# A change to a kernel

A Trainium2 kernel in raw Bass. Each change is traced through the code before it is run; then its result is given, and at the end why.

## The inputs

From the reference program:

~~~python
kernel_name = 'mk_macaron_d1_jaxref_r4_d1dc18'
~~~

The reference program's inputs, by name, type and shape:

~~~text
L0_attn_x: float32 [16, 512, 256]
L0_attn_Wq: float32 [256, 256]
L0_attn_bq: float32 [256]
L0_attn_Wk: float32 [256, 256]
L0_attn_bk: float32 [256]
L0_attn_Wv: float32 [256, 256]
L0_attn_bv: float32 [256]
L0_attn_Wo: float32 [256, 256]
L0_attn_bo: float32 [256]
L0_ffn_sim_matrix: float32 [256, 16]
L0_ffn_gates: float32 [16]
L0_ffn_q_proj: float32 [16, 256, 64]
L0_ffn_k_proj: float32 [16, 256, 64]
L0_ffn_v_proj: float32 [16, 256, 64]
L0_ffn_o_proj: float32 [16, 64, 256]
~~~

## The kernel

This version passes the check below. Parts that the changes do not touch are left out, as marked.

~~~python
from contextlib import ExitStack
import concourse.bass as bass
from concourse import mybir
F32 = mybir.dt.float32
BF16 = mybir.dt.bfloat16
ALU = mybir.AluOpType
ACT = mybir.ActivationFunctionType
ds = bass.ds
P = 128
NB, T, D = 16, 512, 256
KC = D // P
TPB = T // P
TILES = NB * TPB
H, HD = 16, D // 16
HG = 4
GROUPS = H // HG
E, ED = 16, 64
QKV = 3 * ED
TOPK = 31
ROUNDS = (TOPK + 7) // 8
LAST = TOPK - 8 * (ROUNDS - 1) - 1
TH = 8 * (ROUNDS - 1) + LAST
PASSES = 2 * ROUNDS - 1
GANG = 8
LIGHT = (1, 3, 5,)
FOUND = 8 * (ROUNDS - 1)
ORDER = [(p, i, k) for p in range(GANG // 2) for k in range(PASSES) for i in range(2) if k < PASSES - 2 or 2 * p + i not in LIGHT]
STEEP = 2.0 ** 80
LOWER = 2.0 ** 40
STEEPER = 2.0 ** 110
MASKED = -1.0e30
BIG = 3.0e38
CTXW = HG * (HD + 1)
SPAN = 64
UNITS, PAIRS, QUADS = SPAN, SPAN // 2, SPAN // 4
TILE = SPAN // TPB
RING = 16
HALF = RING // 2
RINGX = 7
FIRST, LOOP, FINAL = -2, (2, 13), 17
TURN = 2
SC, EV, TOP, OUTS, GAP, TR, PTE, PV, CT, CTT, CTX = 2, 3, 4, 10, 11, 16, 17, 18, 19, 20, 21
LOW, LCOPY, LTOP, LPICK, LTH = 6, 6, 8, 9, 10
AT = {
    "a": {k: v - 2 * TILE for k, v in {
        "ctx_rec": 69, "ctx_norm": 71, "ctxT": 72, "x": 74, "x_mean": 75, "x_sq": 76, "x_rstd": 77, "h": 78,
        "hT": 79, "h_rinv": 79, "lg": 81, "shift": 82, "top": 83, "pair": 84, "repl": 85, "gate": 87,
        "gate_exp": 88, "gate_em": 89, "gate_sum": 90, "rw": 91, "rwT": 92, "rw_st": 93, "hs": 96, "qkv": 104,
        "qkT": 105, "sc": 107, "sc_max": 107, "sc_nmax": 109, "sc_exp": 110, "sc_rec": 111, "sc_norm": 112,
        "pT": 114, "rb2": 110, "attT": 116, "mix": 117, "y": 119, "out": 120,
    }.items()},
    "b": {k: v - SPAN for k, v in {
        "x_ld": -51, "x_sum": -48, "x_mean": -47, "x_sq": -46, "x_rstd": -45, "h": -44, "hT": -43, "h_rinv": -43,
        "lg": -41, "shift": -40, "top": -39, "pair": -38, "repl": -37, "gate": -34, "gate_exp": -33,
        "gate_em": -32, "gate_sum": -31, "rw": -30, "rwT": -29, "rw_st": -28, "hs": -24, "qkv": -16, "qkT": -15,
        "sc": -14, "sc_max": -13, "sc_nmax": -11, "sc_exp": -10, "sc_rec": -9, "sc_norm": -8, "pT": -6,
        "rb2": -10, "attT": -4, "mix": -3, "y": 0, "y_mean": 2, "y_sq": 3, "y_rstd": 4, "y_norm": 5, "xn": 8,
    }.items()},
}
PROJ = {"Q0": 57 - SPAN, "K0": 59 - SPAN, "V0": 61 - SPAN, "V1": 62 - SPAN, "Q1": 68 - SPAN, "K1": 70 - SPAN}
VMOVE = 7
FILLS = {
    "a": {k: (AT["a"][k], TILE, TILES) for k in ("ctxT", "x", "hT", "lg", "rwT", "qkT", "sc", "pT", "attT", "y")},
    "b": {k: (AT["b"][k], TILE, TILES) for k in ("hT", "lg", "rwT", "qkT", "sc", "pT", "attT", "y", "xn")}
    | {k: (s, SPAN, NB) for k, s in PROJ.items()},
}
CHUNKS = {(n, c): (AT[n]["hs"] + 2 * c, TILE, TILES) for n in "ab" for c in range(4)}
GROUPED = {n: (AT[n]["qkv"], TILE, TILES) for n in "ab"}
MIXES = {n: (AT[n]["mix"], TILE, TILES) for n in "ab"}
class Window:
    def __init__(self, v, lo, hi, turn=1, ahead=0):
        self.v, self.lo, self.hi, self.turn, self.ahead = v, lo, hi, turn, ahead
    def count(self, k, c):
        return self.v * (self.turn * k) + (self.ahead * k + c) if k else c
def due(w, j, slot, period, total):
    if (j - slot) % period:
        return None
    k, c = SPAN // period, (j - slot) // period
    lo, hi = k * w.lo + c, k * w.hi + c
    if hi < 0 or lo >= total:
        return None
    assert 0 <= lo and hi < total
    return w.count(k, c), c
SOON = {"SC": {0: -4, 1: 1, 2: 7, 3: 10}, "EV": {0: -3, 1: 2, 2: 8, 3: 11},
        "TOP": {0: -3, 1: -2, 2: 2, 3: 4, 4: 8, 5: 10, 6: 13, 7: 15}}
def soon(w, j, key, slot, period, total):
    k = SPAN // period
    if w.lo == w.hi:
        for n, at in SOON[key].items():
            if w.lo * SPAN + j == at:
                return n, n - k * w.lo
    at = due(w, j, slot, period, total)
    return None if at and w.lo == w.hi and at[0] in SOON[key] else at
def earlier(w, j, events):
    k_all = c_all = 0
    for slot, period, total in events:
        k, c = SPAN // period, -((slot - j) // period)
        lo, hi = k * w.lo + c, k * w.hi + c
        if hi <= 0:
            continue
        if lo >= total:
            c_all += total
        elif w.lo == w.hi:
            c_all += min(max(lo, 0), total)
        else:
            assert 0 <= lo and hi <= total
            k_all, c_all = k_all + k, c_all + c
    return w.count(k_all, c_all)
def passed(w, c, k):
    p, i = c % GANG // 2, c % 2
    return w.count(SPAN // GANG * len(ORDER), c // GANG * len(ORDER) + ORDER.index((p, i, k)) + 1)
def light(w, j, slot):
    for k, u in enumerate(LIGHT):
        if at := due(w, j, slot + u // 2 * 2, GANG, SPAN // GANG * NB):
            n, c = at
            return n * len(LIGHT) + k, c * len(LIGHT) + k, GANG * c + u
    return None
def fill(n, w, j):
    return earlier(w, j, FILLS[n].values())
def build(nc, x, wqk, bqk, wv, bv, wo, bo, sim, gates, wf, wof, out):
    with ExitStack() as ctx:
        def sb(name, *shape, dtype=F32):
            return ctx.enter_context(nc.sbuf_tensor(name, list(shape), dtype))
        def bank(name):
            return ctx.enter_context(nc.psum_tensor(name, [P, 512], F32))
        def sem(name):
            return ctx.enter_context(nc.semaphore(name))
# ... lines 128 to 150 left out
        QT = sb("QT", P, 2, 2, T)
        KT = sb("KT", P, 2, T)
        V = sb("V", P, TPB, H, 2 * HD)
        Vst = sb("Vst", P, TPB, D)
        S = sb("S", P, RING, T)
        W = sb("W", P, 2, T)
        M8 = sb("M8", P, RING, 8 * ROUNDS)
        OUT = sb("OUT", P, HALF, T, dtype=BF16)
        LM = sb("LM", P, 2, T, dtype=BF16)
        XL = sb("XL", P, 2, T)
# ... lines 161 to 173 left out
        ctxT = sb("ctxT", P, KC, P)
        x1r = sb("x1r", P, RINGX * D)
        RB = sb("RB", P, 2, 4, P)
        HS = sb("HS", P, 2, 4, KC, P)
# ... lines 178 to 180 left out
        xn = sb("xn", P, D)
        smy, mny, vsy, vey, rstdy, nmry = (sb(n, P, 1) for n in ("smy", "mny", "vsy", "vey", "rstdy", "nmry"))
        class Job:
            def __init__(self, n):
                self.n = n
                self.at = AT[n]
                self.x = sb(f"x_{n}", P, TPB, D)
                self.h = sb(f"h_{n}", P, D)
                self.junk = sb(f"junk_{n}", P, D)
                self.hT = sb(f"hT_{n}", P, 2, KC * P)
                self.Lr, self.L, self.R, self.fb, self.fb2, self.pos, self.mk, self.RL, self.eg, self.em, self.rw = (
                    sb(f"{k}_{n}", P, E) for k in ("Lr", "L", "R", "fb", "fb2", "pos", "mk", "RL", "eg", "em", "rw"))
                self.v8 = sb(f"v8_{n}", P, 8)
                self.mr8 = sb(f"mr8_{n}", P, 8)
                (self.sm, self.mn, self.vs, self.ve, self.rstd, self.nmr, self.ss, self.sg, self.rinv, self.na,
                 self.nv, self.gs, self.rgs, self.mxr, self.nm, self.rs, self.rrs) = (
                    sb(f"{k}_{n}", P, 1) for k in ("sm", "mn", "vs", "ve", "rstd", "nmr", "ss", "sg", "rinv", "na",
                                                   "nv", "gs", "rgs", "mxr", "nm", "rs", "rrs"))
                self.rwT = sb(f"rwT_{n}", E, P)
                self.qk = sb(f"qk_{n}", P, 2 * ED)
                self.v = sb(f"v_{n}", P, TPB, 2, ED)
                self.qT = sb(f"qT_{n}", ED, P)
                self.kT = sb(f"kT_{n}", ED, T)
                self.Sr = sb(f"Sr_{n}", P, T)
                self.PTf = sb(f"PTf_{n}", P, T)
                self.attT = sb(f"attT_{n}", P, P)
                self.rows = nc.dram_tensor(f"rows_{n}", (2, E, P), F32, kind="Internal").ap()
                self.F = bank(f"pF{n}")
                self.sem = {k: sem(f"{k}_{n}") for k in (
                    "full", "read", "x_in", "x_sum", "x_mean", "x_sq", "x_eps", "x_rstd", "x_bias", "h_norm", "h_sq",
                    "h_guard", "h_rinv", "shift", "top", "pair", "repl", "gate", "gate_exp", "gate_em", "gate_sum",
                    "gate_rec", "rw", "rw_st", "sc_max", "sc_nmax", "sc_exp", "sc_rec", "sc_norm")}
# ... lines 213 to 221 left out
        LD_ATT = 5 * GROUPS + 4
# ... lines 223 to 234 left out
        s_hs, s_qk, s_qr, s_rb2, s_mix, s_yd = (sem(n) for n in ("s_hs", "s_qk", "s_qr", "s_rb2", "s_mix", "s_yd"))
        block = ctx.enter_context(nc.Block())
        def wait(eng, s, v):
            if not isinstance(v, int) or v > 0:
                eng.wait_ge(s, v)
        def held(eng, s, v):
            wait(eng, s, v)
            eng.sem_inc(s_passed[eng.engine], 1)
        def emit(eng, slot):
            for i in range(FIRST, LOOP[0]):
                for j in range(SPAN):
                    slot(Window(i, i, i), j)
            with eng.Fori(LOOP[0] // TURN, (LOOP[1] + 1) // TURN) as i:
                for a in range(TURN):
                    for j in range(SPAN):
                        slot(Window(i, LOOP[0] + a, LOOP[1] + 1 - TURN + a, TURN, a), j)
            for i in range(LOOP[1] + 1, FINAL + 1):
                for j in range(SPAN):
                    slot(Window(i, i, i), j)
        def tile(J, key, w, j, ahead=0):
            return due(w, j + ahead, J.at[key], TILE, TILES) if key in J.at else None
        def chunk_no(w, j):
            return earlier(w, j, CHUNKS.values())
        def at_proj(key, w, j):
            return due(w, j, PROJ[key], SPAN, NB)
        def at_end(J, key, t):
            if not isinstance(t, int) or key in ("x_rstd", "h_rinv", "y_rstd"):
                return False
            if J.n == "b":
                return t < TPB
            return t >= TILES - (3 if key in ("hs", "sc_nmax", "sc_rec", "mix") else 2)
        def power(eng, ns, src, v1, v2, op1, op2, guarded, out, exponent, guard_ready, out_ready, t):
            ops = (op1,) if op2 is None else (op1, op2)
            ns.tensor_scalar(guarded[:], src[:], v1, v2, *ops).then_inc(guard_ready, 1)
            eng.wait_ge(guard_ready, t + 1)
            ns.tensor_tensor(out[:], guarded[:], exponent[:, 0:1], ALU.pow).then_inc(out_ready, 1)
        def inverse(ends, out, of):
            if ends:
                return nc.vector.reciprocal(out[:], of[:])
            return nc.gpsimd.tensor_tensor(out[:], of[:], minus_one[:, 0:1], ALU.pow)
        def layer(eng, ns, J, w, j, ends):
            q = J.sem
            def mine(key, ahead=0):
                at = tile(J, key, w, j, ahead)
                return at if at and at_end(J, key, at[0]) == ends else None
            if at := mine("ctx_norm"):
                t, c = at
                eng.wait_ge(q["ctx_rec"], t + 1)
                src = ctxr[:, c % 2, :, :].rearrange("p g (h e) -> p g h e", h=HG)
                ns.tensor_tensor(ctxn[:], src[:, :, :, 0:HD],
                                        crec[:].unsqueeze(3).broadcast_to([P, GROUPS, HG, HD]), ALU.mult
                                        ).then_inc(q["ctx_norm"], 1)
            if at := mine("x_mean"):
                t, c = at
                if J.n == "b":
                    held(eng, q["x_sum"], t + 1)
                else:
                    held(eng, q["read"], fill("a", w, j + J.at["x"] - J.at["x_mean"]) + 1)
                ns.tensor_scalar(J.mn[:], J.sm[:], -1.0 / D, None, ALU.mult).then_inc(q["x_mean"], 1)
            if at := mine("x_rstd"):
                t, c = at
                held(eng, q["x_sq"], t + 1)
                power(eng, ns, J.vs, 1.0 / D, 1e-5, ALU.mult, ALU.add, J.ve, J.rstd, minus_half, q["x_eps"], q["x_rstd"], t)
                held(eng, q["x_rstd"], t + 1)
                ns.tensor_scalar(J.nmr[:], J.mn[:], J.rstd[:], None, ALU.mult).then_inc(q["x_bias"], 1)
            if at := mine("h_rinv"):
                t, c = at
                held(eng, q["h_sq"], t + 1)
                power(eng, ns, J.ss, 1e-24, None, ALU.max, None, J.sg, J.rinv, minus_half, q["h_guard"], q["h_rinv"], t)
            if at := mine("shift"):
                t, c = at
                eng.wait_ge(q["read"], fill(J.n, w, j + J.at["lg"] - J.at["shift"]) + 1)
                ns.tensor_tensor(J.L[:], J.Lr[:], sig[:], ALU.subtract).then_inc(q["shift"], 1)
            if at := mine("pair"):
                t, c = at
                held(eng, q["top"], t + 1)
                ns.tensor_copy(J.mr8[:, 0:2], J.v8[:, 0:2]).then_inc(q["pair"], 1)
            if at := mine("gate"):
                t, c = at
                g = q["gate"]
                if ends:
                    wait(eng, g, 7 * t)
                eng.wait_ge(q["repl"], t + 1)
                ns.tensor_tensor(J.fb[:], J.R[:], J.L[:], ALU.subtract).then_inc(g, 1)
                ns.tensor_scalar(J.na[:], J.v8[:, 0:1], 0.0, None, ALU.is_le).then_inc(g, 1)
                ns.tensor_scalar(J.pos[:], J.L[:], 0.0, None, ALU.is_gt).then_inc(g, 1)
                ns.tensor_scalar(J.RL[:], J.L[:], 0.0, None, ALU.max).then_inc(g, 1)
                ns.tensor_scalar(J.nv[:], J.v8[:, 0:1], 0.0, -1.0, ALU.max, ALU.mult).then_inc(g, 1)
                held(eng, g, 7 * t + 5)
# ... lines 324 to 326 left out
            if at := mine("gate_em"):
                t, c = at
                eng.wait_ge(q["gate_exp"], t + 1)
                ns.tensor_tensor(J.em[:], J.eg[:], J.mk[:], ALU.mult).then_inc(q["gate_em"], 1)
            if at := mine("rw"):
                t, c = at
                held(eng, q["gate_sum"], t + 1)
                inverse(ends, J.rgs, J.gs).then_inc(q["gate_rec"], 1)
                held(eng, q["gate_rec"], t + 1)
                ns.tensor_scalar(J.rw[:], J.em[:], J.rgs[:], None, ALU.mult).then_inc(q["rw"], 1)
            for k in range(4):
                if at := mine("hs", -2 * k):
                    t, c = at
                    m = chunk_no(w, j)
                    chunks = [ev for key, ev in CHUNKS.items() if key[1] % 2 == k % 2]
                    eng.wait_ge(s_rb[k % 2], 16 * earlier(w, j, chunks) + 16)
                    wait(eng, s_qk, m - 1)
                    if ends or isinstance(m, int) and m == 4 * TPB:
                        wait(eng, s_hs, m)
                    ns.tensor_tensor(
                        HS[:, k % 2, :, :, :],
                        J.hT[:, c % 2, :].rearrange("p (k t) -> p k t", k=KC).unsqueeze(1).broadcast_to([P, 4, KC, P]),
                        RB[:, k % 2, :, :].unsqueeze(2).broadcast_to([P, 4, KC, P]), ALU.mult).then_inc(s_hs, 1)
            if at := mine("sc_nmax"):
                t, c = at
                held(eng, q["sc_max"], t + 1)
                ns.tensor_scalar(J.nm[:], J.mxr[:], -ED ** -0.5, None, ALU.mult).then_inc(q["sc_nmax"], 1)
            if at := mine("sc_rec"):
                t, c = at
                held(eng, q["sc_exp"], t + 1)
                inverse(ends, J.rrs, J.rs).then_inc(q["sc_rec"], 1)
            if at := mine("mix"):
                t, c = at
                n = earlier(w, j, MIXES.values())
                eng.wait_ge(q["read"], fill(J.n, w, j + J.at["attT"] - J.at["mix"]) + 1)
                eng.wait_ge(s_rb2, 32 * n + 32)
                wait(eng, s_yd, n)
                ns.tensor_tensor(mixT[:], J.attT[:].unsqueeze(1).broadcast_to([P, 8, P]), RB2[:], ALU.mult
                                        ).then_inc(s_mix, 1)
            if at := mine("y_mean"):
                t, c = at
                held(eng, q["read"], fill("b", w, j + J.at["y"] - J.at["y_mean"]) + 1)
                ns.tensor_scalar(mny[:], smy[:], -1.0 / D, None, ALU.mult).then_inc(q["y_mean"], 1)
            if at := mine("y_rstd"):
                t, c = at
                held(eng, q["y_sq"], t + 1)
                power(eng, ns, vsy, 1.0 / D, 1e-5, ALU.mult, ALU.add, vey, rstdy, minus_half, q["y_eps"], q["y_rstd"], t)
                held(eng, q["y_rstd"], t + 1)
                ns.tensor_scalar(nmry[:], mny[:], rstdy[:], None, ALU.mult).then_inc(q["y_bias"], 1)
        x_t = x.rearrange("b (n p) d -> (b n) p d", p=P)
        out_t = out.rearrange("b (n p) d -> (b n) p d", p=P)
        @block.sync
        def _(sp):
# ... lines 380 to 406 left out
            def ffn(J, w, j):
# ... lines 408 to 413 left out
                        sp.dma_start(J.x[:, c % TPB, :], x_t[ds(t, 1)].rearrange("a p d -> (a p) d")).then_inc(q["x_in"], 16)
                if at := tile(J, "rw_st", w, j):
                    t, c = at
                    held(sp, q["read"], fill(J.n, w, j + J.at["rwT"] - J.at["rw_st"]) + 1)
                    if not (isinstance(t, int) and t < 2):
                        held(sp, s_mix, earlier(w, j + J.at["mix"] - J.at["rw_st"] - 2 * TILE, MIXES.values()) + 1)
                    sp.dma_start(J.rows[c % 2], J.rwT[:]).then_inc(q["rw_st"], 16)
                for k in range(4):
                    if at := tile(J, "hs", w, j, 3 - 2 * k):
                        t, c = at
                        held(sp, q["rw_st"], 16 * t + 16)
                        held(sp, s_hs, chunk_no(w, j + 3) - 1)
# ... lines 426 to 430 left out
                if at := tile(J, "rb2", w, j):
                    t, c = at
                    held(sp, q["rw_st"], 16 * t + 16)
                    held(sp, s_mix, earlier(w, j, MIXES.values()))
                    pairs = J.rows[c % 2].rearrange("(c o) t -> o c t", o=2)
                    for o in range(2):
                        sp.dma_start(RB2[o * ED:(o + 1) * ED, :, :], pairs[o].partition_broadcast(ED)
                                     ).then_inc(s_rb2, 16)
                if at := tile(J, "out", w, j):
                    t, c = at
                    held(sp, q["read"], fill("a", w, j + J.at["y"] - J.at["out"]) + 1)
                    sp.dma_start(out_t[ds(t, 1)].rearrange("a p d -> (a p) d"), y[:]).then_inc(q["out_st"], 16)
            def slot(w, j):
                for n in "ab":
                    ffn(jobs[n], w, j)
            emit(sp, slot)
            sp.wait_ge(jobs["a"].sem["out_st"], 16 * TILES)
        @block.tensor
        def _(pe):
# ... lines 450 to 458 left out
            def turn_bias():
                pe.wait_ge(s_ld_wo, 64)
                for c in range(KC):
                    nc.tensor.matmul(pO[0:1, 0:D], bv_col[:, c:c + 1], wo_sb[:, c, :], start=c == 0, stop=False)
                nc.tensor.matmul(pO[0:1, 0:D], ones[0:1, 0:1], bo_row[:, 0, :], start=False, stop=True).then_inc(s_bop, 1)
            def ffn(J, w, j):
                q, F = J.sem, J.F
                n = fill(J.n, w, j)
                if at := tile(J, "ctxT", w, j):
# ... lines 468 to 484 left out
                if at := tile(J, "hT", w, j):
# ... lines 486 to 491 left out
                if at := tile(J, "lg", w, j):
# ... lines 493 to 498 left out
                if at := tile(J, "rwT", w, j):
                    t, c = at
                    wait(pe, q["read"], n)
                    pe.wait_ge(q["rw"], t + 1)
                    nc.tensor.transpose(F[0:E, 0:P], J.rw[:], ident[:]).then_inc(q["full"], 1)
                if at := tile(J, "qkT", w, j):
                    t, c = at
                    wait(pe, q["read"], n)
                    held(pe, s_qr, earlier(w, j, GROUPED.values()))
                    for k in range(2):
                        mm = nc.tensor.transpose(F[0:ED, k * P:(k + 1) * P], J.qk[:, k * ED:(k + 1) * ED], ident[:])
                    mm.then_inc(q["full"], 1)
                if at := tile(J, "sc", w, j):
# ... lines 512 to 517 left out
                if at := tile(J, "pT", w, j):
                    t, c = at
                    wait(pe, q["read"], n)
                    pe.wait_ge(q["sc_norm"], t + 1)
                    for k in range(c % TPB + 1):
                        mm = nc.tensor.transpose(F[:, k * P:(k + 1) * P], J.Sr[:, k * P:(k + 1) * P], ident[:])
                    mm.then_inc(q["full"], 1)
                if at := tile(J, "attT", w, j):
# ... lines 526 to 531 left out
                if at := tile(J, "y", w, j, 1):
                    t, c = at
                    if isinstance(t, int) and (J.n, t) == ("b", 0):
                        pe.wait_ge(s_half, 1)
                    wait(pe, q["read"], fill(J.n, w, j + 1))
                    pe.wait_ge(s_mix, earlier(w, j + 1, MIXES.values()))
                    for k in range(4):
                        nc.tensor.matmul(F[:, 0:D], mixT[:, k, :], wof_sb[:, k, :], start=k == 0, stop=False)
                if at := tile(J, "y", w, j):
# ... lines 541 to 546 left out
                if at := tile(J, "xn", w, j):
# ... lines 548 to 553 left out
            def project(w, j):
                q, F = jobs["b"].sem, jobs["b"].F
                for c in range(2):
                    for i, key in enumerate((f"Q{c}", f"K{c}")):
                        if not at_proj(key, w, j):
                            continue
                        wait(pe, q["read"], fill("b", w, j))
                        for k in range(KC):
                            mm = nc.tensor.matmul(F[:], wqk_sb[:, i * KC + k, c * P:(c + 1) * P], xnT[:, k, :],
                                                  start=k == 0, stop=k == KC - 1)
                        mm.then_inc(q["full"], 1)
                    if at_proj(f"V{c}", w, j):
                        wait(pe, q["read"], fill("b", w, j))
                        for m in range(2):
                            for k in range(KC):
# ... lines 569 to 572 left out
            def scores(n, c):
                m, g = c % QUADS // GROUPS, c % GROUPS
                for h in range(HG):
                    r = 32 * h
                    nc.tensor.matmul(pST[h][:], QT[r:r + 32, g // 2, g % 2, m * P:(m + 1) * P], KT[r:r + 32, g // 2, :],
                                     start=True, stop=True).then_inc(s_sc, 1)
            def group(J, w, j):
                for k in range(4):
                    if at := tile(J, "hs", w, j, -1 - 2 * k):
                        t, c = at
                        if k == 0:
                            wait(pe, s_qr, earlier(w, j, GROUPED.values()))
                        if isinstance(t, int) and (J.n, t) == ("b", 0):
                            pe.wait_ge(s_ld_wf[k], 16)
                        pe.wait_ge(s_hs, chunk_no(w, j))
                        for e in range(4):
                            for i in range(KC):
                                at = (4 * k + e) * QKV
                                mm = nc.tensor.matmul(pQ[:, 0:QKV], HS[:, k % 2, e, i, :], wf_sb[:, i, at:at + QKV],
                                                      start=k + e + i == 0, stop=(k, e, i) == (3, 3, 1))
                        mm.then_inc(s_qk, 1)
            def slot(w, j):
                for n in "ab":
                    ffn(jobs[n], w, j)
                if (w.lo, j) == (-1, 0):
                    turn_bias()
                    pe.wait_ge(s_ld_att, 16 * LD_ATT)
                project(w, j)
                if at := due(w, j, TR, 4, QUADS * NB):
                    n, c = at
                    pe.wait_ge(s_ev, w.count(SPAN, 4 * (c + 4)) if w.lo != w.hi else min(4 * (n + 4), UNITS * NB))
                    for h in range(HG):
                        pe.wait_ge(s_gap, w.count(SPAN, 4 * c + h + 1))
                        r = (4 * c + h) % RING
                        for k in range(TPB):
                            keys = slice(k * P, (k + 1) * P)
                            nc.tensor.matmul(pST[h][:, keys], S[:, r, keys], ident[:], is_transpose=True,
                                             start=True, stop=False)
                            mm = nc.tensor.matmul(pST[h][:, keys], OUT[:, r % HALF, keys], steep[:], start=False, stop=True)
                        mm.then_inc(s_pt, 1)
                if at := due(w, j, CTT, 4, QUADS * NB):
                    n, c = at
                    pe.wait_ge(s_oc, n + 1)
                    nc.tensor.transpose(pO[:, P:2 * P], cT[:], ident[:]).then_inc(s_ot, 1)
                if at := soon(w, j, "SC", SC, 4, QUADS * NB):
                    n, c = at
                    if c % QUADS in (0, 2):
                        key = "K0" if c % QUADS == 0 else "K1"
                        sl = PROJ[key] + (c - c % QUADS) * 4
                        pe.wait_ge(jobs["b"].sem["read"], fill("b", w, sl) + 1)
                    wait(pe, s_ev, w.count(SPAN, 4 * c))
                    wait(pe, s_pe, w.count(SPAN, 4 * (c - 3)))
                    scores(n, c)
                if at := due(w, j, PV, 4, QUADS * NB):
                    n, c = at
                    g = c % GROUPS
                    if c % QUADS < GROUPS:
                        pe.wait_ge(s_vm, w.count(GROUPS, c // QUADS * GROUPS + g + 1))
                    wait(pe, s_o, n)
                    pe.wait_ge(s_pe, w.count(SPAN, 4 * (c + 1)))
                    for k in range(TPB):
                        for h in range(HG):
                            mm = nc.tensor.matmul(pO[32 * h:32 * h + 32, 0:P], V[:, k, HG * g + h, :],
                                                  PTs[:, h, k * P:(k + 1) * P], start=k == 0, stop=k == TPB - 1)
                    mm.then_inc(s_pv, 1)
                for n in "ab":
                    group(jobs[n], w, j)
            emit(pe, slot)
        @block.scalar
        def _(act):
# ... lines 643 to 655 left out
                if at := tile(J, "x_sq", w, j):
# ... lines 657 to 667 left out
                if at := tile(J, "gate_exp", w, j):
# ... lines 669 to 671 left out
                if at := tile(J, "gate_sum", w, j):
# ... lines 673 to 675 left out
                if at := tile(J, "sc_exp", w, j):
# ... lines 677 to 681 left out
                if at := tile(J, "sc_norm", w, j):
# ... lines 683 to 686 left out
                if at := tile(J, "qkv", w, j):
# ... lines 688 to 702 left out
            def leave(J, w, j):
# ... lines 704 to 706 left out
                if tile(J, "ctxT", w, j):
                    act.wait_ge(q["full"], n)
                    nc.scalar.copy(ctxT[:], two).then_inc(q["read"], 1)
                if at := tile(J, "x", w, j):
                    t, c = at
                    act.wait_ge(q["full"], n)
                    nc.scalar.activation(J.x[:, c % TPB, :], F[:, 0:D], ACT.Copy, accum_out=J.sm[:]).then_inc(q["read"], 1)
                if at := tile(J, "hT", w, j):
                    t, c = at
                    if not (isinstance(t, int) and t < 2):
                        act.wait_ge(s_hs, chunk_no(w, j + J.at["hs"] + 6 - J.at["hT"] - 2 * TILE) + 1)
                    act.wait_ge(q["full"], n)
                    nc.scalar.copy(J.hT[:, c % 2, :], F[:, 0:D]).then_inc(q["read"], 1)
                if at := tile(J, "lg", w, j):
                    t, c = at
                    act.wait_ge(q["h_rinv"], t + 1)
                    act.wait_ge(q["full"], n)
                    nc.scalar.activation(J.Lr[:], F[:, 0:E], ACT.Copy, scale=J.rinv[:]).then_inc(q["read"], 1)
                if at := tile(J, "rwT", w, j):
                    t, c = at
                    wait(act, q["rw_st"], 16 * t)
                    act.wait_ge(q["full"], n)
                    nc.scalar.copy(J.rwT[:], F[0:E, 0:P]).then_inc(q["read"], 1)
                if at := tile(J, "qkT", w, j):
                    t, c = at
# ... lines 732 to 735 left out
                if at := tile(J, "sc", w, j):
# ... lines 737 to 740 left out
                if at := tile(J, "pT", w, j):
# ... lines 742 to 744 left out
                    nc.scalar.copy(J.PTf[:, 0:wide], F[:, 0:wide]).then_inc(q["read"], 1)
                if at := tile(J, "attT", w, j):
                    t, c = at
                    wait(act, s_mix, earlier(w, j, MIXES.values()))
                    act.wait_ge(q["full"], n)
                    nc.scalar.copy(J.attT[:], F[:, 0:P]).then_inc(q["read"], 1)
                if at := tile(J, "y", w, j):
                    t, c = at
# ... lines 753 to 760 left out
                if at := tile(J, "xn", w, j):
# ... lines 762 to 779 left out
                        nc.scalar.copy(Vst[:, 2 * c:2 * c + 2, :], F[:].rearrange("p (n m) -> p n m", n=2)
                                       ).then_inc(q["read"], 1)
            def slot(w, j):
                if (w.lo, j) == divmod(AT["b"]["hs"], SPAN):
                    act.wait_ge(s_ld_wof, 16)
                    nc.scalar.mul(wof_sb[:], wof_sb[:], 0.5).then_inc(s_half, 1)
                if (w.lo, j) == (-1, 0):
# ... lines 787 to 795 left out
                if at := soon(w, j, "EV", EV, 4, QUADS * NB):
                    n, c = at
                    wait(act, s_pt, w.count(SPAN, 4 * (c - 3)))
                    for h in range(HG):
                        act.wait_ge(s_sc, w.count(SPAN, 4 * c + h + 1))
                        nc.scalar.copy(S[:, (4 * c + h) % RING, :], pST[h][:]).then_inc(s_ev, 1)
                if at := due(w, j, PTE, 4, QUADS * NB):
# ... lines 803 to 857 left out
        def _(dve):
# ... lines 859 to 880 left out
            nc.vector.memset(V[:, :, :, HD:HD + 1], 1.0).then_inc(s_ini, 1)
            dve.wait_ge(s_ini, 3)
            def ffn(J, w, j):
                q = J.sem
                if at := tile(J, "ctx_rec", w, j):
                    t, c = at
                    held(dve, s_o, GROUPS * t + GROUPS)
                    nc.vector.reciprocal(crec[:], ctxr[:, c % 2, :, :].rearrange("p g (h e) -> p g h e", h=HG)[:, :, :, HD]
                                         ).then_inc(q["ctx_rec"], 1)
                if at := tile(J, "top", w, j):
                    t, c = at
                    held(dve, q["shift"], t + 1)
                    nc.vector.max(J.v8[:], J.L[:]).then_inc(q["top"], 1)
                if at := tile(J, "repl", w, j):
                    t, c = at
                    held(dve, q["pair"], t + 1)
                    nc.vector.match_replace(J.R[:], J.mr8[:], J.L[:], -BIG).then_inc(q["repl"], 1)
                if at := tile(J, "sc_max", w, j):
                    t, c = at
                    held(dve, q["read"], fill(J.n, w, j + J.at["sc"] - J.at["sc_max"]) + 1)
                    nc.vector.reduce_max(J.mxr[:], J.Sr[:, 0:(c % TPB + 1) * P], axis=mybir.AxisListType.X
                                         ).then_inc(q["sc_max"], 1)
            def last_round(w, j):
                if at := light(w, j, LTOP):
                    n, c, u = at
                    held(dve, s_lx, n + 1)
                    nc.vector.max(M8[:, u % RING, FOUND:FOUND + 8], XL[:, c % 2, :]).then_inc(s_ltop, 1)
            def slot(w, j):
                if (w.lo, j) == (-1, 0):
                    dve.wait_ge(s_ld_att, 16 * LD_ATT)
                    nc.vector.tensor_tensor(kbias[:], bias[:, :, 0, 1], bias[:, :, 1, 1], ALU.add).then_inc(s_kb, 1)
                if at := soon(w, j, "TOP", TOP, 2, PAIRS * NB):
                    n, c = at
                    src = [S[:, (2 * c + i) % RING, :] for i in range(2)]
                    for p, i, k in ORDER:
                        u = 2 * c + i
                        if p != c % (GANG // 2):
                            continue
                        m = M8[:, u % RING, k // 2 * 8:k // 2 * 8 + 8]
                        if k == 0:
                            held(dve, s_ev, w.count(SPAN, u + 1))
                        else:
                            held(dve, s_tk, passed(w, u, k - 1))
                        if k % 2 == 0:
                            nc.vector.max(m, src[i]).then_inc(s_tk, 1)
                        else:
                            nc.vector.match_replace(W[:, i, :], m, src[i], -BIG).then_inc(s_tk, 1)
                            src[i] = W[:, i, :]
                        if (i, k) == (1, 1):
                            last_round(w, j)
                if soon(w, j, "TOP", TOP, 2, PAIRS * NB) is None:
                    last_round(w, j)
                for n in "ab":
                    ffn(jobs[n], w, j)
                    layer(dve, nc.vector, jobs[n], w, j, True)
# ... lines 936 to 956 left out
            def ffn(J, w, j):
                layer(pool, nc.gpsimd, J, w, j, False)
            def slot(w, j):
                if at := light(w, j, LCOPY):
                    n, c, u = at
                    r = u % RING
                    wait(pool, s_ltop, n - 1)
                    pool.wait_ge(s_low, n + 1)
                    nc.gpsimd.tensor_tensor(XL[:, c % 2, :], S[:, r, :], LM[:, c % 2, :], ALU.subtract).then_inc(s_lx, 1)
                if at := light(w, j, LPICK):
                    n, c, u = at
                    r = u % RING
                    held(pool, s_low, n + 1)
                    nc.gpsimd.tensor_scalar(pos[:], cnt[:, c % 2, :], -1.0 / LOWER, -float(TH + 1), ALU.mult, ALU.max).then_inc(s_lpos, 1)
                    wait(pool, s_lval, n)
                    held(pool, s_lpos, n + 1)
                    nc.gpsimd.tensor_scalar(pick[:], iota[:], pos[:], None, ALU.is_equal).then_inc(s_lpick, 1)
                    pool.wait_ge(s_lpick, n + 1)
                    wait(pool, s_lth, n - 1)
                    pool.wait_ge(s_ltop, n + 1)
                    nc.gpsimd.tensor_tensor(picked[:, c % 2, :], pick[:], M8[:, r, FOUND - 1:FOUND + 7], ALU.mult
                                            ).then_inc(s_lval, 1)
                for n in "ab":
                    ffn(jobs[n], w, j)
            emit(pool, slot)
def kernel(**inputs):
# ... lines 983 to 986 left out
    def heads(w):
        w = w.reshape(GROUPS, HG, HD, -1)
        w = np.concatenate([w, np.zeros_like(w)], axis=2)
        return w.reshape(GROUPS, P, -1)
    def by_chunk(w):
        return w.reshape(-1, P, w.shape[-1]).transpose(1, 0, 2)
# ... lines 993 to 1009 left out
    args = [nc.dram_tensor(f"in_{k}", a.shape, mybir.dt.from_np(a.dtype), kind="ExternalInput").ap()
            for k, a in arrays.items()]
    out = nc.dram_tensor("out_y", (NB, T, D), F32, kind="ExternalOutput").ap()
# ... lines 1013 to 1016 left out
~~~

## The check

Each version is built for the chip and then run in the instruction-level simulator with its race detector on. The run must end, and the outputs must be finite and agree with the reference within bounds. A version can fail by a data race, a semaphore race, a deadlock, NaN or inf, wrong values, a read of memory that it has not written, or a refusal by the build. The simulator fills memory that was never written with NaN and refuses most reads of bytes that still belong to an earlier tile.

## Change 1, to the kernel above

~~~diff
--- before.py
+++ after.py
@@ -45,28 +45,64 @@
     "a": {k: v - 2 * TILE for k, v in {
         "ctx_rec": 69, "ctx_norm": 71, "ctxT": 72, "x": 74, "x_mean": 75, "x_sq": 76, "x_rstd": 77, "h": 78,
         "hT": 79, "h_rinv": 79, "lg": 81, "shift": 82, "top": 83, "pair": 84, "repl": 85, "gate": 87,
-        "gate_exp": 88, "gate_em": 89, "gate_sum": 90, "rw": 91, "rwT": 92, "rw_st": 93, "hs": 96, "qkv": 104,
+        "gate_exp": 88, "gate_em": 89, "gate_sum": 90, "rw": 91, "rwT": 92, "rw_st": 93, "hs0": 96, "hs1": 98, "hs2": 100, "hs3": 102, "qkv": 104,
         "qkT": 105, "sc": 107, "sc_max": 107, "sc_nmax": 109, "sc_exp": 110, "sc_rec": 111, "sc_norm": 112,
         "pT": 114, "rb2": 110, "attT": 116, "mix": 117, "y": 119, "out": 120,
     }.items()},
     "b": {k: v - SPAN for k, v in {
         "x_ld": -51, "x_sum": -48, "x_mean": -47, "x_sq": -46, "x_rstd": -45, "h": -44, "hT": -43, "h_rinv": -43,
         "lg": -41, "shift": -40, "top": -39, "pair": -38, "repl": -37, "gate": -34, "gate_exp": -33,
-        "gate_em": -32, "gate_sum": -31, "rw": -30, "rwT": -29, "rw_st": -28, "hs": -24, "qkv": -16, "qkT": -15,
+        "gate_em": -32, "gate_sum": -31, "rw": -30, "rwT": -29, "rw_st": -28, "hs0": -24, "hs1": -22, "hs2": -20, "hs3": -18, "qkv": -16, "qkT": -15,
         "sc": -14, "sc_max": -13, "sc_nmax": -11, "sc_exp": -10, "sc_rec": -9, "sc_norm": -8, "pT": -6,
         "rb2": -10, "attT": -4, "mix": -3, "y": 0, "y_mean": 2, "y_sq": 3, "y_rstd": 4, "y_norm": 5, "xn": 8,
     }.items()},
 }
+LASTS = {
+    59: {k: v + 3 * TILE - SPAN for k, v in AT["a"].items()} | {
+        "sc_max": 59, "sc_nmax": 59, "sc_exp": 60, "sc_rec": 60, "sc_norm": 61, "pT": 61, "rb2": 58, "attT": 62,
+        "mix": 63, "y": 67, "out": 68},
+    60: {
+        "ctx_rec": 36, "ctx_norm": 36, "ctxT": 37, "x": 40, "x_mean": 40, "x_sq": 41, "x_rstd": 41, "h": 42,
+        "hT": 42, "h_rinv": 42, "lg": 45, "shift": 45, "top": 47, "pair": 47, "repl": 48, "gate": 48,
+        "gate_exp": 49, "gate_em": 49, "gate_sum": 50, "rw": 50, "rwT": 51, "rw_st": 51, "hs0": 56, "hs1": 58,
+        "hs2": 60, "hs3": 62, "qkv": 64, "qkT": 65, "sc": 68, "sc_max": 68, "sc_nmax": 68, "sc_exp": 69,
+        "sc_rec": 69, "sc_norm": 70, "pT": 70, "rb2": 68, "attT": 71, "mix": 72, "y": 75, "out": 76},
+    61: {
+        "ctx_rec": 52, "ctx_norm": 52, "ctxT": 53, "x": 56, "x_mean": 56, "x_sq": 57, "x_rstd": 57, "h": 58,
+        "hT": 58, "h_rinv": 58, "lg": 60, "shift": 60, "top": 61, "pair": 61, "repl": 62, "gate": 62,
+        "gate_exp": 63, "gate_em": 63, "gate_sum": 64, "rw": 64, "rwT": 64, "rw_st": 65, "hs0": 69, "hs1": 74,
+        "hs2": 79, "hs3": 84, "qkv": 86, "qkT": 87, "sc": 88, "sc_max": 88, "sc_nmax": 88, "sc_exp": 90,
+        "sc_rec": 90, "sc_norm": 91, "pT": 92, "rb2": 88, "attT": 93, "mix": 94, "y": 96, "out": 97},
+    62: {
+        "ctx_rec": 66, "ctx_norm": 66, "ctxT": 69, "x": 72, "x_mean": 72, "x_sq": 73, "x_rstd": 73, "h": 74,
+        "hT": 76, "h_rinv": 75, "lg": 77, "shift": 77, "top": 78, "pair": 78, "repl": 79, "gate": 79,
+        "gate_exp": 80, "gate_em": 80, "gate_sum": 81, "rw": 81, "rwT": 81, "rw_st": 82, "hs0": 88, "hs1": 90,
+        "hs2": 92, "hs3": 94, "qkv": 96, "qkT": 97, "sc": 98, "sc_max": 98, "sc_nmax": 98, "sc_exp": 99,
+        "sc_rec": 99, "sc_norm": 100, "pT": 100, "rb2": 98, "attT": 101, "mix": 102, "y": 104, "out": 105},
+    63: {
+        "ctx_rec": 82, "ctx_norm": 82, "ctxT": 82, "x": 83, "x_mean": 83, "x_sq": 84, "x_rstd": 84, "h": 85,
+        "hT": 85, "h_rinv": 85, "lg": 86, "shift": 86, "top": 87, "pair": 87, "repl": 88, "gate": 88,
+        "gate_exp": 89, "gate_em": 89, "gate_sum": 90, "rw": 90, "rwT": 91, "rw_st": 91, "hs0": 97, "hs1": 99,
+        "hs2": 101, "hs3": 103, "qkv": 105, "qkT": 106, "sc": 107, "sc_max": 107, "sc_nmax": 107, "sc_exp": 108,
+        "sc_rec": 108, "sc_norm": 109, "pT": 109, "rb2": 107, "attT": 110, "mix": 111, "y": 113, "out": 114},
+}
+def slot_of(n, key, t):
+    if n == "a" and t in LASTS:
+        return (NB - 1) * SPAN + LASTS[t][key]
+    return AT[n][key] + t * TILE
+def events(n, key):
+    last = [t for t in LASTS if n == "a"]
+    return [(AT[n][key], TILE, TILES - len(last))] + [(slot_of(n, key, t), SPAN, 1) for t in last]
 PROJ = {"Q0": 57 - SPAN, "K0": 59 - SPAN, "V0": 61 - SPAN, "V1": 62 - SPAN, "Q1": 68 - SPAN, "K1": 70 - SPAN}
 VMOVE = 7
 FILLS = {
-    "a": {k: (AT["a"][k], TILE, TILES) for k in ("ctxT", "x", "hT", "lg", "rwT", "qkT", "sc", "pT", "attT", "y")},
-    "b": {k: (AT["b"][k], TILE, TILES) for k in ("hT", "lg", "rwT", "qkT", "sc", "pT", "attT", "y", "xn")}
-    | {k: (s, SPAN, NB) for k, s in PROJ.items()},
+    "a": [ev for k in ("ctxT", "x", "hT", "lg", "rwT", "qkT", "sc", "pT", "attT", "y") for ev in events("a", k)],
+    "b": [ev for k in ("hT", "lg", "rwT", "qkT", "sc", "pT", "attT", "y", "xn") for ev in events("b", k)]
+    + [(s, SPAN, NB) for s in PROJ.values()],
 }
-CHUNKS = {(n, c): (AT[n]["hs"] + 2 * c, TILE, TILES) for n in "ab" for c in range(4)}
-GROUPED = {n: (AT[n]["qkv"], TILE, TILES) for n in "ab"}
-MIXES = {n: (AT[n]["mix"], TILE, TILES) for n in "ab"}
+CHUNKS = [[ev for n in "ab" for ev in events(n, f"hs{k}")] for k in range(4)]
+GROUPED = [ev for n in "ab" for ev in events(n, "qkv")]
+MIXES = [ev for n in "ab" for ev in events(n, "mix")]
 class Window:
     def __init__(self, v, lo, hi, turn=1, ahead=0):
         self.v, self.lo, self.hi, self.turn, self.ahead = v, lo, hi, turn, ahead
@@ -116,7 +152,7 @@
             return n * len(LIGHT) + k, c * len(LIGHT) + k, GANG * c + u
     return None
 def fill(n, w, j):
-    return earlier(w, j, FILLS[n].values())
+    return earlier(w, j, FILLS[n])
 def build(nc, x, wqk, bqk, wv, bv, wo, bo, sim, gates, wf, wof, out):
     with ExitStack() as ctx:
         def sb(name, *shape, dtype=F32):
@@ -252,9 +288,18 @@
                 for j in range(SPAN):
                     slot(Window(i, i, i), j)
         def tile(J, key, w, j, ahead=0):
-            return due(w, j + ahead, J.at[key], TILE, TILES) if key in J.at else None
+            if w.lo == w.hi and J.n == "a" and key in J.at:
+                for t in LASTS:
+                    if SPAN * w.lo + j + ahead == slot_of("a", key, t):
+                        return t, t - TPB * w.lo
+            at = due(w, j + ahead, J.at[key], TILE, TILES) if key in J.at else None
+            return None if at and w.lo == w.hi and J.n == "a" and at[0] in LASTS else at
+        def apart(J, t, key, other, back=0):
+            if isinstance(t, int):
+                return slot_of(J.n, other, t - back) - slot_of(J.n, key, t)
+            return J.at[other] - J.at[key] - back * TILE
         def chunk_no(w, j):
-            return earlier(w, j, CHUNKS.values())
+            return earlier(w, j, sum(CHUNKS, []))
         def at_proj(key, w, j):
             return due(w, j, PROJ[key], SPAN, NB)
         def at_end(J, key, t):
@@ -262,7 +307,7 @@
                 return False
             if J.n == "b":
                 return t < TPB
-            return t >= TILES - (3 if key in ("hs", "sc_nmax", "sc_rec", "mix") else 2)
+            return t >= TILES - (3 if key[:2] == "hs" or key in ("sc_nmax", "sc_rec", "mix") else 2)
         def power(eng, ns, src, v1, v2, op1, op2, guarded, out, exponent, guard_ready, out_ready, t):
             ops = (op1,) if op2 is None else (op1, op2)
             ns.tensor_scalar(guarded[:], src[:], v1, v2, *ops).then_inc(guard_ready, 1)
@@ -289,7 +334,7 @@
                 if J.n == "b":
                     held(eng, q["x_sum"], t + 1)
                 else:
-                    held(eng, q["read"], fill("a", w, j + J.at["x"] - J.at["x_mean"]) + 1)
+                    held(eng, q["read"], fill("a", w, j + apart(J, t, "x_mean", "x")) + 1)
                 ns.tensor_scalar(J.mn[:], J.sm[:], -1.0 / D, None, ALU.mult).then_inc(q["x_mean"], 1)
             if at := mine("x_rstd"):
                 t, c = at
@@ -303,7 +348,7 @@
                 power(eng, ns, J.ss, 1e-24, None, ALU.max, None, J.sg, J.rinv, minus_half, q["h_guard"], q["h_rinv"], t)
             if at := mine("shift"):
                 t, c = at
-                eng.wait_ge(q["read"], fill(J.n, w, j + J.at["lg"] - J.at["shift"]) + 1)
+                eng.wait_ge(q["read"], fill(J.n, w, j + apart(J, t, "shift", "lg")) + 1)
                 ns.tensor_tensor(J.L[:], J.Lr[:], sig[:], ALU.subtract).then_inc(q["shift"], 1)
             if at := mine("pair"):
                 t, c = at
@@ -335,10 +380,10 @@
                 held(eng, q["gate_rec"], t + 1)
                 ns.tensor_scalar(J.rw[:], J.em[:], J.rgs[:], None, ALU.mult).then_inc(q["rw"], 1)
             for k in range(4):
-                if at := mine("hs", -2 * k):
+                if at := mine(f"hs{k}"):
                     t, c = at
                     m = chunk_no(w, j)
-                    chunks = [ev for key, ev in CHUNKS.items() if key[1] % 2 == k % 2]
+                    chunks = CHUNKS[k % 2] + CHUNKS[k % 2 + 2]
                     eng.wait_ge(s_rb[k % 2], 16 * earlier(w, j, chunks) + 16)
                     wait(eng, s_qk, m - 1)
                     if ends or isinstance(m, int) and m == 4 * TPB:
@@ -357,8 +402,8 @@
                 inverse(ends, J.rrs, J.rs).then_inc(q["sc_rec"], 1)
             if at := mine("mix"):
                 t, c = at
-                n = earlier(w, j, MIXES.values())
-                eng.wait_ge(q["read"], fill(J.n, w, j + J.at["attT"] - J.at["mix"]) + 1)
+                n = earlier(w, j, MIXES)
+                eng.wait_ge(q["read"], fill(J.n, w, j + apart(J, t, "mix", "attT")) + 1)
                 eng.wait_ge(s_rb2, 32 * n + 32)
                 wait(eng, s_yd, n)
                 ns.tensor_tensor(mixT[:], J.attT[:].unsqueeze(1).broadcast_to([P, 8, P]), RB2[:], ALU.mult
@@ -414,12 +459,12 @@
                         sp.dma_start(J.x[:, c % TPB, :], x_t[ds(t, 1)].rearrange("a p d -> (a p) d")).then_inc(q["x_in"], 16)
                 if at := tile(J, "rw_st", w, j):
                     t, c = at
-                    held(sp, q["read"], fill(J.n, w, j + J.at["rwT"] - J.at["rw_st"]) + 1)
+                    held(sp, q["read"], fill(J.n, w, j + apart(J, t, "rw_st", "rwT")) + 1)
                     if not (isinstance(t, int) and t < 2):
-                        held(sp, s_mix, earlier(w, j + J.at["mix"] - J.at["rw_st"] - 2 * TILE, MIXES.values()) + 1)
+                        held(sp, s_rb2, 32 * earlier(w, j + apart(J, t, "rw_st", "mix", 2), MIXES) + 32)
                     sp.dma_start(J.rows[c % 2], J.rwT[:]).then_inc(q["rw_st"], 16)
                 for k in range(4):
-                    if at := tile(J, "hs", w, j, 3 - 2 * k):
+                    if at := tile(J, f"hs{k}", w, j, 3):
                         t, c = at
                         held(sp, q["rw_st"], 16 * t + 16)
                         held(sp, s_hs, chunk_no(w, j + 3) - 1)
@@ -431,14 +476,14 @@
                 if at := tile(J, "rb2", w, j):
                     t, c = at
                     held(sp, q["rw_st"], 16 * t + 16)
-                    held(sp, s_mix, earlier(w, j, MIXES.values()))
+                    held(sp, s_mix, earlier(w, j, MIXES))
                     pairs = J.rows[c % 2].rearrange("(c o) t -> o c t", o=2)
                     for o in range(2):
                         sp.dma_start(RB2[o * ED:(o + 1) * ED, :, :], pairs[o].partition_broadcast(ED)
                                      ).then_inc(s_rb2, 16)
                 if at := tile(J, "out", w, j):
                     t, c = at
-                    held(sp, q["read"], fill("a", w, j + J.at["y"] - J.at["out"]) + 1)
+                    held(sp, q["read"], fill("a", w, j + apart(J, t, "out", "y")) + 1)
                     sp.dma_start(out_t[ds(t, 1)].rearrange("a p d -> (a p) d"), y[:]).then_inc(q["out_st"], 16)
             def slot(w, j):
                 for n in "ab":
@@ -504,7 +549,7 @@
                 if at := tile(J, "qkT", w, j):
                     t, c = at
                     wait(pe, q["read"], n)
-                    held(pe, s_qr, earlier(w, j, GROUPED.values()))
+                    held(pe, s_qr, earlier(w, j, GROUPED))
                     for k in range(2):
                         mm = nc.tensor.transpose(F[0:ED, k * P:(k + 1) * P], J.qk[:, k * ED:(k + 1) * ED], ident[:])
                     mm.then_inc(q["full"], 1)
@@ -534,7 +579,7 @@
                     if isinstance(t, int) and (J.n, t) == ("b", 0):
                         pe.wait_ge(s_half, 1)
                     wait(pe, q["read"], fill(J.n, w, j + 1))
-                    pe.wait_ge(s_mix, earlier(w, j + 1, MIXES.values()))
+                    pe.wait_ge(s_mix, earlier(w, j + 1, MIXES))
                     for k in range(4):
                         nc.tensor.matmul(F[:, 0:D], mixT[:, k, :], wof_sb[:, k, :], start=k == 0, stop=False)
                 if at := tile(J, "y", w, j):
@@ -578,10 +623,10 @@
                                      start=True, stop=True).then_inc(s_sc, 1)
             def group(J, w, j):
                 for k in range(4):
-                    if at := tile(J, "hs", w, j, -1 - 2 * k):
+                    if at := tile(J, f"hs{k}", w, j, -1):
                         t, c = at
                         if k == 0:
-                            wait(pe, s_qr, earlier(w, j, GROUPED.values()))
+                            wait(pe, s_qr, earlier(w, j, GROUPED))
                         if isinstance(t, int) and (J.n, t) == ("b", 0):
                             pe.wait_ge(s_ld_wf[k], 16)
                         pe.wait_ge(s_hs, chunk_no(w, j))
@@ -714,7 +759,7 @@
                 if at := tile(J, "hT", w, j):
                     t, c = at
                     if not (isinstance(t, int) and t < 2):
-                        act.wait_ge(s_hs, chunk_no(w, j + J.at["hs"] + 6 - J.at["hT"] - 2 * TILE) + 1)
+                        act.wait_ge(s_hs, chunk_no(w, j + apart(J, t, "hT", "hs3", 2)) + 1)
                     act.wait_ge(q["full"], n)
                     nc.scalar.copy(J.hT[:, c % 2, :], F[:, 0:D]).then_inc(q["read"], 1)
                 if at := tile(J, "lg", w, j):
@@ -745,7 +790,7 @@
                     nc.scalar.copy(J.PTf[:, 0:wide], F[:, 0:wide]).then_inc(q["read"], 1)
                 if at := tile(J, "attT", w, j):
                     t, c = at
-                    wait(act, s_mix, earlier(w, j, MIXES.values()))
+                    wait(act, s_mix, earlier(w, j, MIXES))
                     act.wait_ge(q["full"], n)
                     nc.scalar.copy(J.attT[:], F[:, 0:P]).then_inc(q["read"], 1)
                 if at := tile(J, "y", w, j):
@@ -780,7 +825,7 @@
                         nc.scalar.copy(Vst[:, 2 * c:2 * c + 2, :], F[:].rearrange("p (n m) -> p n m", n=2)
                                        ).then_inc(q["read"], 1)
             def slot(w, j):
-                if (w.lo, j) == divmod(AT["b"]["hs"], SPAN):
+                if (w.lo, j) == divmod(AT["b"]["hs0"], SPAN):
                     act.wait_ge(s_ld_wof, 16)
                     nc.scalar.mul(wof_sb[:], wof_sb[:], 0.5).then_inc(s_half, 1)
                 if (w.lo, j) == (-1, 0):
@@ -897,7 +942,7 @@
                     nc.vector.match_replace(J.R[:], J.mr8[:], J.L[:], -BIG).then_inc(q["repl"], 1)
                 if at := tile(J, "sc_max", w, j):
                     t, c = at
-                    held(dve, q["read"], fill(J.n, w, j + J.at["sc"] - J.at["sc_max"]) + 1)
+                    held(dve, q["read"], fill(J.n, w, j + apart(J, t, "sc_max", "sc")) + 1)
                     nc.vector.reduce_max(J.mxr[:], J.Sr[:, 0:(c % TPB + 1) * P], axis=mybir.AxisListType.X
                                          ).then_inc(q["sc_max"], 1)
             def last_round(w, j):
~~~

### Trace

1. Hunks in order.
 - Tables: `hs` becomes `hs0`..`hs3` (96, 98, 100, 102; b: -24, -22, -20, -18). `LASTS` gives job a's tiles 59–63 their own slots. `slot_of` and `events` are new. The per-job values of `FILLS`, and `CHUNKS`, `GROUPED`, `MIXES`, become lists.
 - `fill`, `tile`, `chunk_no`, `at_end` follow; `apart` replaces `J.at[..]` differences.
 - `layer`: `x_mean`, `shift`, `hs{k}`, `mix` use them (HS, RB, mixT, s_rb, s_qk, s_hs).
 - Sync: `rw_st` now waits on `s_rb2` instead of `s_mix` (DRAM `rows`); RB loads and `rb2` are re-keyed.
 - Tensor, scalar, vector: the same re-keying (bank F, pQ, hT, attT).

2. Is the counting still right? Job a's regular events now total 59, plus five single events with period 64. In a static window a single event counts min(max(lo,0),1), which is 1 exactly when its slot is strictly past. In looped windows (hi at most 13) `earlier` asserts hi <= total. The worst regular event is ctxT at slot 40: with j+1 = 64, c = 2, so hi = 54, within 59. The earliest single event is ctxT of 59 at 960+24 = 984: (984-66)//64 = 14, so hi = -1 and it is skipped. `tile` returns t - 4*w.lo, the same c as `due`, so c%2 and c%4 keep their parity. In the loop `tile` does not filter, but regular tile 59 would begin at 37+944 = 981, in window 15, past the loop. No assertion fires.

3. Do two fills of bank F share a slot, which would give both the same n? Relative to 960, `ctxT, x, hT, lg, rwT, qkT, sc, pT, attT, y` are:
 - 58: 8 10 15 17 28 41 43 50 52 55
 - 59: 24 26 31 33 44 57 59 61 62 67
 - 60: 37 40 42 45 51 65 68 70 71 75
 - 61: 53 56 58 60 64 87 88 92 93 96
 - 62: 69 72 76 77 81 97 98 100 101 104
 - 63: 82 83 85 86 91 106 107 109 110 113
 Tile 57 adds 12 25 27 34 36 39, tile 56 adds 9 11 18 20 23. Merging these finds no duplicate. The early y matmuls fill at 38, 54, 66, 74, 95, 103, 112, none of which holds another fill. The bank's hand-over holds.

4. Does the new `rw_st` wait protect `rows[c % 2]`? It is read by `rb2` and by the RB loads of t-2. The wait is `held(sp, s_rb2, 32 * earlier(... "mix", 2 ...) + 32)`. It counts mixes but waits on rb2 loads, so the two orders must agree. Modulo 16, a's rb2 is 14 and mix 5 of the next turn; b's rb2 is 6 and mix 13: they alternate. At the tail, rb2/mix of a are 30/37, 46/53, 58/63, 68/72, 88/94, 98/102, 107/111, strictly alternating, and b's last mix is at -67+1008-960 = -19. Each rb2 first waits for all earlier mixes, so 32n+32 needs both DMAs of load n at full count; no other load's increments can fill it.

5. Can the sync queue block on itself there? rb2 of t-2 must be issued before `rw_st` of t: 60: 46 before 51; 61: 58 before 65; 62: 68 before 82; 63: 88 before 91. The old wait would have named mix 61 at 94 for an `rw_st` at 91. Progress holds.

6. Mix of t-2 used to imply that the RB loads of t-2 had landed. The Trainium skill's DMA page says that two DMAs on one queue are not ordered and only the completion semaphore is. What else covers the RB read? The load of hs1 of t-1 passes `held(sp, s_hs, chunk_no(w, j + 3) - 1)`, which counts hs3 of t-2, whose multiply waited on s_rb. For 63: 62's hs1 load is at 87, before 91. For 62: 71 before 82. For 61: 55 before 65. For 60: 47 before 51. Steady a: 47+16t before 61+16t; b: -105 before -92. Covered in every case.

7. HS, RB and pQ. Chunk slots of 59..63 start at 48, 56, 69, 88, 97 and are distinct; tensor consumes at +1, with `chunk_no` counting the one chunk just made. `at_end` keeps 61–63 on Vector by `key[:2] == "hs"`, with `wait(eng, s_hs, m)` at the engine change. The first pQ matmul is at 57, 70, 89, 98; the previous qkv at 56, 64, 86, 96, counted by `GROUPED`. Each qkv comes after its hs3+1 (64 after 63, 86 after 85, 96 after 95, 105 after 104).

8. Other single buffers in the tail.
 - hT: the overwrite waits for hs3 of t-2: 42/38, 58/54, 76/62, 85/84; for 63, `apart` gives -1, the right chunk.
 - kT and v turn to a new sequence at 60: qkT at 65 after sc 59 at 59; qkv at 64 after attT 59 at 62.
 - crec: ctx_rec at 36, 52, 66, 82 follows Vector's waits on reads at 27, 43, 59, 72, past ctxT at 24, 37, 53, 69. Its data's last CTX slot is 33, 49, 65, 81.
 - attT: each copy waits all mixes before it; mixT waits s_yd n, with y 55, 67, 75, 96, 104 before mix 63, 72, 94, 102, 111.
 - L, em: rw 43, 50, 64, 81 precedes shift 45, 60, 77, 86.

9. Does squeezing producer and consumer into one slot deadlock? On Vector, `ffn` runs before `layer`, so top/pair, repl/gate and sc_max/sc_nmax are in order. Crowded slot 88: repl 63, sc_max 61, then gate 63, hs0 62, sc_nmax 61; sc_max needs sc from Tensor and Scalar, neither needing Vector's later work in that slot. Slot 90: rw 63 needs gate_sum from em at 89, and sc_rec needs sc_exp from nmax at 88. New pairings are h with hT (42, 58, 85) and sc_norm with pT (61, 70, 100, 109). These need Scalar to run `ffn` before `leave` in a slot; that call order lies in left-out lines. The table never asks for the opposite order, since x_sq follows x by a slot and sc_exp follows sc. This stays the unprovable part.

10. Names: every key of `AT["a"]` is in each `LASTS` entry, `divmod(AT["b"]["hs0"], SPAN)` equals the old point, and no printed `hs` lookup is left. No tensor or operand shape changes.

11. Weighing: no printed line yields a fault. The riskiest access is the `rows` store of tile 63 at 91, closed by the s_rb2 wait for rb2 and the s_hs wait at 87 for RB. The remaining risk is an in-slot cycle on Scalar. The forecast is a pass.

Verdict before the run: it passes the check (chance of passing: 82 in 100).

### Result

The version passed the check. It also gave the right result on a Trainium2 chip.

## Why change 1 passed

A near version failed with a data race:

~~~text
RaceCondition: Single-core race (core 0)
WRITE(qk_a) without proper synchronization with prior op READ(qk_a) which is PE instruction #20986, but this WRITE is only synchronized with PE instructions through #20985.
Prior Instruction I-12750 :  PE Matmult out=[dt.float32@pFa_set:[[512, 64], [1, 128]]] in=[dt.float32@ident_set:[[128, 128], [1, 128]], dt.float32@qk_a_set:[[128, 128], [1, 64]]] start_tensor_calc=True stop_tensor_calc=True is_transpose=True tile_size=(128, 64) tile_position=(0, 0) 
Current Instruction I-22586 : ACT TensorCopy wait:S[s_qk]>=500 out=[dt.float32@qk_a_set:[[128, 128], [1, 128]]] in=[dt.float32@pQ_set:[[512, 128], [1, 128]]] 
~~~

From that version to this one (the hunks that bear on the fault; one other is left out):

~~~diff
--- before.py
+++ after.py
@@ -66,10 +66,10 @@
         "hT": 42, "h_rinv": 42, "lg": 45, "shift": 45, "top": 47, "pair": 47, "repl": 48, "gate": 48,
         "gate_exp": 49, "gate_em": 49, "gate_sum": 50, "rw": 50, "rwT": 51, "rw_st": 51, "hs0": 56, "hs1": 58,
-        "hs2": 60, "hs3": 62, "qkv": 64, "qkT": 64, "sc": 68, "sc_max": 68, "sc_nmax": 68, "sc_exp": 69,
+        "hs2": 60, "hs3": 62, "qkv": 64, "qkT": 65, "sc": 68, "sc_max": 68, "sc_nmax": 68, "sc_exp": 69,
         "sc_rec": 69, "sc_norm": 70, "pT": 70, "rb2": 68, "attT": 71, "mix": 72, "y": 75, "out": 76},
     61: {
         "ctx_rec": 52, "ctx_norm": 52, "ctxT": 53, "x": 56, "x_mean": 56, "x_sq": 57, "x_rstd": 57, "h": 58,
         "hT": 58, "h_rinv": 58, "lg": 60, "shift": 60, "top": 61, "pair": 61, "repl": 62, "gate": 62,
-        "gate_exp": 63, "gate_em": 63, "gate_sum": 64, "rw": 64, "rwT": 65, "rw_st": 66, "hs0": 69, "hs1": 74,
+        "gate_exp": 63, "gate_em": 63, "gate_sum": 64, "rw": 64, "rwT": 64, "rw_st": 65, "hs0": 69, "hs1": 74,
         "hs2": 79, "hs3": 84, "qkv": 86, "qkT": 87, "sc": 88, "sc_max": 88, "sc_nmax": 88, "sc_exp": 90,
         "sc_rec": 90, "sc_norm": 91, "pT": 92, "rb2": 88, "attT": 93, "mix": 94, "y": 96, "out": 97},
@@ -84,6 +84,6 @@
         "hT": 85, "h_rinv": 85, "lg": 86, "shift": 86, "top": 87, "pair": 87, "repl": 88, "gate": 88,
         "gate_exp": 89, "gate_em": 89, "gate_sum": 90, "rw": 90, "rwT": 91, "rw_st": 91, "hs0": 97, "hs1": 99,
-        "hs2": 101, "hs3": 103, "qkv": 105, "qkT": 105, "sc": 106, "sc_max": 106, "sc_nmax": 106, "sc_exp": 107,
-        "sc_rec": 107, "sc_norm": 108, "pT": 108, "rb2": 106, "attT": 109, "mix": 110, "y": 112, "out": 113},
+        "hs2": 101, "hs3": 103, "qkv": 105, "qkT": 106, "sc": 107, "sc_max": 107, "sc_nmax": 107, "sc_exp": 108,
+        "sc_rec": 108, "sc_norm": 109, "pT": 109, "rb2": 107, "attT": 110, "mix": 111, "y": 113, "out": 114},
 }
 def slot_of(n, key, t):
~~~

The place that could most easily have broken is the hand-over of `qk_a` between Scalar's `qkv` copy and Tensor's `qkT` transposes in the hand-set slots of `LASTS`. Tensor's only printed wait on that copy before those transposes is `held(pe, s_qr, earlier(w, j, GROUPED))`, and `earlier` counts only events in slots strictly before the current one.

For tile 60, `"qkv": 64, "qkT": 65` puts the copy one slot earlier. The count is then 64 of b plus 61 of a, which is 125, so the transposes wait for their own copy.

The near version had both at 64. The event at 960 + 64 = 1024 is not yet counted there, so Tensor waited for 124 and could read `qk_a` before tile 60's copy. The message fits: the WRITE waits `S[s_qk]>=500`, four chunks times 125 groups, which is tile 60. It is synchronized with Tensor through #20985, while the READ is #20986. That READ is likely tile 60's own first transpose, issued after the last chunk's matmul at slot 63.

Tile 63 had the same coincidence at 105 and is now 105/106 (the near form there not run to a message). Moving `qkT` to 65 would have met tile 61's `rwT` fill at 65, so that moved to 64. The deciding rule comes from the code; the message confirms it.

The trace in hindsight. The forecast was right, but no step decided the real risk. Step 7 checked `qkv` against the chunks and step 3 listed the `qkT` slots; no step compared `qkv` with `qkT` under the strict count of `earlier`. The pairs are 56/57, 64/65, 86/87, 96/97 and 105/106.

Step 9 is false in "New pairings are h with hT (42, 58, 85) and sc_norm with pT (61, 70, 100, 109)": others are new, among them `rw` with `rwT` at 64 and 81, and `rwT` with `rw_st` at 51 and 91. Its Scalar order rested on left-out lines; the pass, in the simulator and on the chip, shows that this order did not hang.

To carry over. When events get hand-set slots and a wait's value is a count of events in strictly earlier slots, check for each producer and consumer that the producer's slot is strictly smaller; a shared slot makes the wait one short.
